# A change to a kernel

A Trainium2 kernel in Tile for eight cores. Each change is traced through the code before it is run; then its result is given, and at the end why.

## The reference

~~~python
import numpy as np
import jax
import jax.numpy as jnp
def _softmax(x, axis=-1):
    return jax.nn.softmax(x, axis=axis)
def _gelu(x):
    return jax.nn.gelu(x, approximate=True)
def _silu(x):
    return jax.nn.silu(x)
def _sigmoid(x):
    return jax.nn.sigmoid(x)
def _layernorm(x, axis=-1, eps=1e-05):
    m = jnp.mean(x, axis=axis, keepdims=True)
    v = jnp.var(x, axis=axis, keepdims=True)
    return (x - m) / jnp.sqrt(v + eps)
def _scatter_add(tgt, idx, src, axis=0):
    return tgt.at[idx].add(src)
def _segment_sum(src, seg, n):
    return jax.ops.segment_sum(src, seg, n)
kernel_name = 'mk_seq_preln_d1_jaxref_r8_f338ad'
def setup_float32(seed: int=0):
    np.random.seed(seed)
    _w = jnp.asarray
    def _L0_attn_setup():
        import jax, jax.numpy as jnp
        import numpy as np
        B, S, E, H, D = (4, 256, 128, 16, 64)
        def _large_negative_number(dtype):
            return jnp.asarray(-0.7 * jnp.finfo(dtype).max, dtype=dtype)
        key = jax.random.key(0)
        k1, k2, k3 = jax.random.split(key, 3)
        x = jax.random.normal(k1, (B, S, E), dtype=jnp.float32)
        qkv_w = jax.random.normal(k2, (E, H, 3 * D), dtype=jnp.float32) * (1.0 / np.sqrt(E))
        qkv_b = jnp.zeros((H, 3 * D), dtype=jnp.float32)
        out_w = jax.random.normal(k3, (H, D, E), dtype=jnp.float32) * (1.0 / np.sqrt(H * D))
        out_b = jnp.zeros((E,), dtype=jnp.float32)
        return {'x': x, 'qkv_w': qkv_w, 'qkv_b': qkv_b, 'out_w': out_w, 'out_b': out_b}
    _L0_attn_in = _L0_attn_setup()
    def _L0_ffn_setup():
        import jax, jax.numpy as jnp
        import numpy as np
        TOP_K = 2
        def _ffn(x, gw, uw, dw):
            return jax.nn.silu(x @ gw.T) * (x @ uw.T) @ dw.T
        key = jax.random.key(0)
        ks = jax.random.split(key, 8)
        w = lambda k, shape: jax.random.normal(k, shape, jnp.float32) * 0.02
        return dict(x=jax.random.normal(ks[0], (4, 256, 128), jnp.float32), gate_w=w(ks[1], (8, 128)), expert_gate=w(ks[2], (8, 352, 128)), expert_up=w(ks[3], (8, 352, 128)), expert_down=w(ks[4], (8, 128, 352)), shared_gate=w(ks[5], (352, 128)), shared_up=w(ks[6], (352, 128)), shared_down=w(ks[7], (128, 352)))
    _L0_ffn_in = _L0_ffn_setup()
    _d = {'L0_attn_x': _L0_attn_in['x'], 'L0_attn_qkv_w': _L0_attn_in['qkv_w'], 'L0_attn_qkv_b': _L0_attn_in['qkv_b'], 'L0_attn_out_w': _L0_attn_in['out_w'], 'L0_attn_out_b': _L0_attn_in['out_b'], 'L0_ffn_gate_w': _L0_ffn_in['gate_w'], 'L0_ffn_expert_gate': _L0_ffn_in['expert_gate'], 'L0_ffn_expert_up': _L0_ffn_in['expert_up'], 'L0_ffn_expert_down': _L0_ffn_in['expert_down'], 'L0_ffn_shared_gate': _L0_ffn_in['shared_gate'], 'L0_ffn_shared_up': _L0_ffn_in['shared_up'], 'L0_ffn_shared_down': _L0_ffn_in['shared_down']}
    _x0 = _d['L0_attn_x']
    _d['L0_attn_x'] = jax.random.normal(jax.random.fold_in(jax.random.key(0), 1), (1, 2048, 128), dtype=_x0.dtype)
    del _x0
    return _d
def reference_float32(L0_attn_x, L0_attn_qkv_w, L0_attn_qkv_b, L0_attn_out_w, L0_attn_out_b, L0_ffn_gate_w, L0_ffn_expert_gate, L0_ffn_expert_up, L0_ffn_expert_down, L0_ffn_shared_gate, L0_ffn_shared_up, L0_ffn_shared_down):
    def _L0_attn_ref(x, qkv_w, qkv_b, out_w, out_b):
        import jax, jax.numpy as jnp
        import numpy as np
        B, S, E, H, D = (4, 256, 128, 16, 64)
        def _large_negative_number(dtype):
            return jnp.asarray(-0.7 * jnp.finfo(dtype).max, dtype=dtype)
        qkv = jnp.einsum('bse,ehd->bshd', x, qkv_w) + qkv_b
        q, k, v = jnp.split(qkv, 3, axis=-1)
        logits = jnp.einsum('bqhd,bkhd->bhqk', q, k)
        logits = logits / jnp.sqrt(jnp.asarray(q.shape[-1], logits.dtype))
        mask = jnp.tril(jnp.ones((q.shape[1], q.shape[1]), dtype=jnp.bool_))
        logits = jnp.where(mask, logits, _large_negative_number(logits.dtype))
        probs = jax.nn.softmax(logits, axis=-1)
        attn = jnp.einsum('bhqk,bkhd->bqhd', probs, v)
        return jnp.einsum('bqhd,hde->bqe', attn, out_w) + out_b
    def _L0_ffn_ref(x, gate_w, expert_gate, expert_up, expert_down, shared_gate, shared_up, shared_down):
        import jax, jax.numpy as jnp
        import numpy as np
        TOP_K = 2
        def _ffn(x, gw, uw, dw):
            return jax.nn.silu(x @ gw.T) * (x @ uw.T) @ dw.T
        B, S, H = x.shape
        xf = x.reshape(-1, H)
        T = xf.shape[0]
        E = expert_gate.shape[0]
        shared = _ffn(xf, shared_gate, shared_up, shared_down)
        logits = xf @ gate_w.T
        probs = jax.nn.softmax(logits, axis=-1)
        topw, topi = jax.lax.top_k(probs, TOP_K)
        topw = topw / (topw.sum(-1, keepdims=True) + 1e-20)
        comb = jnp.zeros((T, E), xf.dtype).at[jnp.arange(T)[:, None], topi].add(topw)
        def body(acc, ws):
            gw, uw, dw, wcol = ws
            return (acc + _ffn(xf, gw, uw, dw) * wcol[:, None], None)
        routed, _ = jax.lax.scan(body, jnp.zeros_like(xf), (expert_gate, expert_up, expert_down, comb.T))
        return (shared + routed).reshape(B, S, H)
    x = L0_attn_x
    x = x + _L0_attn_ref(_layernorm(x, axis=-1), L0_attn_qkv_w, L0_attn_qkv_b, L0_attn_out_w, L0_attn_out_b)
    x = x + _L0_ffn_ref(_layernorm(x, axis=-1), L0_ffn_gate_w, L0_ffn_expert_gate, L0_ffn_expert_up, L0_ffn_expert_down, L0_ffn_shared_gate, L0_ffn_shared_up, L0_ffn_shared_down)
    return x
_drawn_inputs = setup_float32
def setup_float32(seed=0):
    import zlib
    import numpy as np
    out = dict(_drawn_inputs(seed))
    spreads = {'L0_attn_qkv_b': (0.0, 0.1), 'L0_attn_out_b': (0.0, 0.1)}
    factors = {'L0_ffn_gate_w': 8.0,
     'L0_ffn_expert_gate': 8.0,
     'L0_ffn_expert_up': 8.0,
     'L0_ffn_expert_down': 8.0,
     'L0_ffn_shared_gate': 5.962,
     'L0_ffn_shared_up': 5.923,
     'L0_ffn_shared_down': 5.963}
    for name, (base, spread) in spreads.items():
        noise = np.random.default_rng([zlib.crc32(name.encode()), seed]).standard_normal(out[name].shape)
        drawn = base * np.exp(spread * noise) if base else spread * noise
        out[name] = jnp.asarray(drawn.astype(out[name].dtype))
    for name, factor in factors.items():
        out[name] = (out[name] * factor).astype(out[name].dtype)
    return out
def setup_inputs():
    return {k: jnp.asarray(v).astype(jnp.bfloat16) for k, v in setup_float32(0).items()}
def reference(**inputs):
    out = reference_float32(**{k: v.astype(jnp.float32) for k, v in inputs.items()})
    return jax.tree.map(lambda v: v.astype(jnp.bfloat16), out)
~~~

## The kernel

This version passes the check below.

~~~python
from contextlib import ExitStack
from concourse import mybir
import concourse.bass as bass
BF = mybir.dt.bfloat16
HF = mybir.dt.float16
F32 = mybir.dt.float32
U32 = mybir.dt.uint32
ACT = mybir.ActivationFunctionType
ALU = mybir.AluOpType
ET = mybir.EngineType
W8 = ("core_a", "core_b", "hbm")
GRP = [list(range(8))]
def input_shard_spec():
    return {
        "L0_attn_qkv_w": (None, W8, None),
        "L0_attn_qkv_b": (W8, None),
        "L0_ffn_expert_gate": (W8, None, None),
        "L0_ffn_expert_up": (W8, None, None),
        "L0_ffn_expert_down": (W8, None, None),
    }
def kernel(tc, ins, outs):
    nc = tc.nc
    st = ExitStack()
    x = ins["L0_attn_x"]
    out = outs[0]
    V, A, PE, GP, SP = nc.vector, nc.scalar, nc.tensor, nc.gpsimd, nc.sync
    C_ = st.enter_context(tc.sbuf_pool(name="const", bufs=1))
    Wk = st.enter_context(tc.sbuf_pool(name="work", bufs=2))
    psM = st.enter_context(tc.psum_pool(name="psM", bufs=2))
    psS = st.enter_context(tc.psum_pool(name="psS", bufs=2))
    xnT = C_.tile([128, 2048], HF, name="xnT0")
    xnTc = [None] + [C_.tile([128, 8, 64], HF, name=f"xnT{c}") for c in (1, 2, 3)]
    recvA = C_.tile([128, 8, 128], HF, name="recvA")
    recv2 = C_.tile([128, 8, 64], HF, name="recv2")
    recv3 = C_.tile([128, 8, 64], HF, name="recv3")
    wall = C_.tile([128, 8, 1152], BF, name="wall")
    finA = C_.tile([128, 8, 128], BF, name="finA")
    fin2 = C_.tile([64, 8, 128], BF, name="fin2")
    fin3 = C_.tile([64, 8, 128], BF, name="fin3")
    sched = tc.manual_schedule(engines={ET.PE, ET.Activation, ET.DVE, ET.Pool, ET.SP})
    sched.__enter__()
    A.preload_act_table_set("natural_log_exp_and_others")
    x0 = C_.tile([128, 4, 128], BF, name="x0")
    xsrc = x[0, 0:512, :].rearrange("(t p) e -> p t e", p=128)
    wqkv = C_.tile([128, 3, 2, 64], BF, name="wqkv")
    bqn = C_.tile([3, 2, 64], BF, name="bqn")
    xo1 = C_.tile([64, 1, 128], BF, name="xo1")
    xo23 = C_.tile([128, 1, 128], BF, name="xo23")
    pidA = A.partition_id()
    own = lambda c, p: x[0, bass.ds(p * 64 + 512 * c, 64), :]
    A.dma_start(out=xo1[:, 0, :], in_=own(1, pidA))
    for i in range(2):
        SP.dma_start(out=x0[:, 2 * i:2 * i + 2, :], in_=xsrc[:, 2 * i:2 * i + 2, :])
    for h in range(2):
        SP.dma_start(out=wqkv[:, :, h, :], in_=ins["L0_attn_qkv_w"][:, h, :].rearrange("e (k d) -> e k d", k=3))
    SP.dma_start(out=bqn[:], in_=ins["L0_attn_qkv_b"][:, :].rearrange("h (k d) -> k h d", k=3))
    pidS = SP.partition_id()
    SP.dma_start(out=xo23[0:64, 0, :], in_=own(2, pidS))
    SP.dma_start(out=xo23[64:128, 0, :], in_=own(3, pidS))
    nat = {}
    for nm, pre in (("e", "L0_ffn_expert_"), ("s", "L0_ffn_shared_")):
        for k, w in enumerate(("gate", "up")):
            src = ins[pre + w]
            src = src[0, :, :] if nm == "e" else src[:, :]
            t = C_.tile([88, 4, 128], BF, name=f"nat_{nm}{w}")
            SP.dma_start(out=t[:], in_=src.rearrange("(b p) e -> p b e", p=88))
            nat[nm, k] = t
        src = ins[pre + "down"]
        src = src[0, :, :] if nm == "e" else src[:, :]
        t = C_.tile([128, 352], BF, name=f"nat_{nm}down")
        SP.dma_start(out=t[:], in_=src)
        nat[nm, 2] = t
    wo = C_.tile([128, 8, 128], BF, name="wo")
    SP.dma_start(out=wo[:], in_=ins["L0_attn_out_w"][:, :, :].rearrange("(r h) d e -> (h d) r e", h=2))
    gwn = C_.tile([8, 128], BF, name="gwn")
    SP.dma_start(out=gwn[:], in_=ins["L0_ffn_gate_w"][:, :])
    obb = C_.tile([128, 128], BF, name="obb")
    SP.dma_start(out=obb[:], in_=ins["L0_attn_out_b"][:].unsqueeze(0).to_broadcast([128, 128]))
    xo = C_.tile([128, 3, 128], BF, name="xo")
    for c in range(4):
        dst = xo[64 * c:64 * c + 64, 0, :] if c < 2 else xo[0:64, c - 1, :]
        SP.dma_start(out=dst, in_=own(c, pidS))
    warm = C_.tile([128, 512], BF, name="warm")
    V.memset(warm[:], 0.0)
    idh = C_.tile([128, 128], HF, name="idh")
    idb = C_.tile([128, 128], BF, name="idb")
    eps = C_.tile([128, 1], F32, name="eps")
    V.memset(eps[:], 1e-5)
    idf = C_.tile([128, 128], F32, name="idf")
    GP.memset(idf[:], 0.0)
    GP.affine_select(out=idf[:], in_=idf[:], pattern=[[-1, 128]], compare_op=ALU.not_equal, fill=1.0, base=0,
                     channel_multiplier=1)
    GP.tensor_copy(out=idh[:], in_=idf[:])
    GP.tensor_copy(out=idb[:], in_=idf[:])
    VA = C_.tile([128, 16, 2, 65], HF, name="VA")
    GP.memset(VA[:, :, :, 64:65], 1.0)
    mhalf = C_.tile([128, 2], F32, name="mhalf")
    GP.memset(mhalf[:], -0.5)
    wsh = C_.tile([128, 1152], BF, name="wsh")
    wmine = C_.tile([128, 1152], BF, name="wmine")
    GP.memset(wmine[:], 0.0)
    GP.memset(wsh[:], 0.0)
    iot = C_.tile([128, 8], F32, name="iot")
    GP.iota(iot[:], pattern=[[1, 8]], base=0, channel_multiplier=0, allow_small_or_imprecise_dtypes=True)
    cvec = C_.tile([128, 8], F32, name="cvec")
    GP.memset(cvec[:], 1e-20)
    GP.memset(cvec[:, 0:2], 1.0)
    cstack = ExitStack()
    cc = cstack.enter_context(tc.collective(
        replica_groups=GRP,
        shared_outs=[t[:] for t in (*xnTc[1:], recvA, recv2, recv3, wall, finA, fin2, fin3)], sems=11))
    sems = list(cc.sems)
    nsem = [0]
    def bcast(dst, src, **kw):
        k = nsem[0]
        nsem[0] += 1
        n = cc.remote_dma_broadcast_einops(dst, src, remote_sem=sems[k], **kw)
        cc.wait_inc(sems[k], n, acquire=[dst])
    wps = psM.tile([128, 512], F32, name="wps", tag="acc1", bufs=1)
    def warmup(n, w=128):
        for i in range(n):
            PE.matmul(wps[:, 0:w], lhsT=warm[:, 0:128], rhs=warm[:, 0:w], start=True, stop=True)
    def stats(src, mv, i, n=128):
        sts = Wk.tile([128, 6], F32, name="sts", bufs=4)
        V.bn_stats(out=sts[0:n, :], in_=src)
        V.bn_aggr(out=mv[0:n, i, :], in_=sts[0:n, :])
    def rstd_act(mv, rs, nt, n=128):
        lnv = Wk.tile([128, 4], F32, name="lnv", bufs=4)
        A.activation(out=lnv[0:n, 0:nt], in_=mv[0:n, 0:nt, 1], func=ACT.Ln, bias=eps[0:n, :])
        A.activation(out=rs[0:n, 0:nt], in_=lnv[0:n, 0:nt], func=ACT.Exp, scale=-0.5)
    def norm(eng, dst, src, mv, rs, i, n=128):
        eng.tensor_scalar(out=dst, in0=src, scalar1=mv[0:n, i, 0:1], scalar2=rs[0:n, i:i + 1], op0=ALU.subtract,
                          op1=ALU.mult)
    QT = C_.tile([128, 2048], HF, name="QT")
    KT = C_.tile([128, 2048], HF, name="KT")
    bq = C_.tile([128, 3], F32, name="bq")
    wq = [wqkv[:, k, :, :].rearrange("p h d -> p (h d)") for k in range(3)]
    def proj_k(cols, src):
        n = cols.stop - cols.start
        pk = psM.tile([128, 512], F32, name="pk", tag="misc")
        PE.matmul(pk[:, 0:n], lhsT=wq[1], rhs=src, start=True, stop=True)
        V.tensor_scalar_add(out=KT[:, cols], in0=pk[:, 0:n], scalar1=bq[:, 1:2])
    def proj_q(cols, src, act=False):
        n = cols.stop - cols.start
        pq = psM.tile([128, 512], F32, name="pq", tag="misc")
        PE.matmul(pq[:, 0:n], lhsT=wq[0], rhs=src, start=True, stop=True)
        if act:
            A.activation(out=QT[:, cols], in_=pq[:, 0:n], func=ACT.Identity, bias=bq[:, 0:1])
        else:
            V.tensor_scalar_add(out=QT[:, cols], in0=pq[:, 0:n], scalar1=bq[:, 0:1])
    def proj_v(t0, srcs):
        n = len(srcs)
        pv = psM.tile([128, 4, 2, 64], F32, name="pv", tag="misc")
        for i, s in enumerate(srcs):
            PE.matmul(pv[:, i, :, :], lhsT=s, rhs=wq[2], start=True, stop=True)
        V.tensor_copy(out=VA[:, t0:t0 + n, :, 0:64], in_=pv[:, 0:n])
    mv0 = C_.tile([128, 4, 2], F32, name="mv0")
    rs0 = C_.tile([128, 4], F32, name="rs0")
    mvo = C_.tile([128, 2, 2], F32, name="mvo")
    V.memset(mvo[:], 1.0)
    rso = C_.tile([128, 2], F32, name="rso")
    xn0 = C_.tile([128, 4, 128], HF, name="xn0")
    warmup(9, 512)
    for t in range(2):
        stats(x0[:, t, :], mv0, t)
    rstd_act(mv0[:, 0:2, :], rs0[:, 0:2], 2)
    for t in range(2, 4):
        stats(x0[:, t, :], mv0, t)
    rstd_act(mv0[:, 2:4, :], rs0[:, 2:4], 2)
    xno = C_.tile([128, 2, 128], HF, name="xno")
    xto = C_.tile([128, 2, 128], HF, name="xto")
    tps = []
    for i in range(2):
        for t in (2 * i, 2 * i + 1):
            norm(V, xn0[:, t, :], x0[:, t, :], mv0, rs0, t)
        if i == 0:
            stats(xo1[:, 0, :], mvo, 0, 64)
            rstd_act(mvo[:, 0:1, :], rso[:, 0:1], 1, 64)
        tp = psM.tile([128, 2, 128], HF, name="tp", tag="misc")
        for t in range(2):
            PE.transpose(tp[:, t, :], xn0[:, 2 * i + t, :], idh[:])
        warmup(3)
        tps.append(tp)
    norm(V, xno[0:64, 0, :], xo1[:, 0, :], mvo, rso, 0, 64)
    tpb = psM.tile([128, 3], BF, name="tpb", tag="acc0", bufs=1)
    PE.transpose(tpb[:], bqn[:].rearrange("p h d -> p (h d)"), idb[0:3, 0:3])
    V.tensor_copy(out=bq[:], in_=tpb[:])
    for i in range(2):
        A.copy(out=xnT[:, 256 * i:256 * i + 256], in_=tps[i][:].rearrange("p a b -> p (a b)"))
    def own_T(i):
        n = 64 if i == 0 else 128
        tp = psM.tile([128, 128], HF, name="tpo", tag="misc")
        PE.transpose(tp[:, 0:n], xno[0:n, i, :], idh[0:n, 0:n])
        V.tensor_copy(out=xto[:, i, 0:n], in_=tp[:, 0:n])
        for j, c in enumerate((1,) if i == 0 else (2, 3)):
            bcast(xnTc[c][:], xto[:, i, 64 * j:64 * j + 64], repeat="R p f -> S p R f")
    for i in range(2):
        t = psS.tile([128, 2, 512], F32, name="kq", tag="s")
        cols = slice(256 * i, 256 * i + 256)
        PE.matmul(t[:, 0, 0:256], lhsT=wq[1], rhs=xnT[:, cols], start=True, stop=True)
        PE.matmul(t[:, 1, 0:256], lhsT=wq[0], rhs=xnT[:, cols], start=True, stop=True)
        warmup(2)
        if i == 0:
            V.tensor_scalar_add(out=KT[:, cols], in0=t[:, 0, 0:256], scalar1=bq[:, 1:2])
            A.activation(out=QT[:, cols], in_=t[:, 1, 0:256], func=ACT.Identity, bias=bq[:, 0:1])
            own_T(0)
        else:
            V.tensor_scalar_add(out=QT[:, cols], in0=t[:, 1, 0:256], scalar1=bq[:, 0:1])
            V.tensor_scalar_add(out=KT[:, cols], in0=t[:, 0, 0:256], scalar1=bq[:, 1:2])
    warmup(6)
    def own23():
        stats(xo23[:, 0, :], mvo, 1)
        ve = C_.tile([128, 1], F32, name="veo")
        V.tensor_scalar_add(out=ve[:], in0=mvo[:, 1, 1:2], scalar1=1e-5)
        GP.tensor_tensor(out=rso[:, 1:2], in0=ve[:], in1=mhalf[:, 0:1], op=ALU.pow)
    def own23n():
        norm(V, xno[:, 1, :], xo23[:, 0, :], mvo, rso, 1)
    def xchunk(c):
        s = xnTc[c][:].rearrange("p r j -> p (r j)")
        return s
    def tri(c, half):
        k, qo = 4 * c + 2 * half, 256 * half
        segs = []
        for h in range(2):
            o = 128 + 384 * h
            segs += [(h, k, qo, 256, o), (h, k + 1, qo + 128, 128, o + 256)]
        return dict(c=c, segs=segs, lo=128, hi=896, mask=True)
    groups = []
    for c in range(4):
        gl = [tri(c, 0),
              dict(c=c, segs=[(h, 4 * c + i, 256, 256, 512 * h + 256 * i) for h in range(2) for i in range(2)], lo=0,
                   hi=1024, mask=False),
              tri(c, 1)]
        for kb in range(4 * c):
            gl.append(dict(c=c, segs=[(h, kb, 0, 512, 512 * h) for h in range(2)], lo=0, hi=1024, mask=False))
        gl[-1]["last"] = True
        groups += gl
    accs = [[None, None] for _ in range(4)]
    Pp = st.enter_context(tc.sbuf_pool(name="P", bufs=4))
    def emit_S(g):
        s = psS.tile([128, 1024], F32, name="s", tag="s")
        n = len(g["segs"]) // 2
        for i in range(n):
            for h in range(2):
                (hh, kb, qo, w, o) = g["segs"][h * n + i]
                PE.matmul(s[:, o:o + w], lhsT=KT[64 * h:64 * h + 64, 128 * kb:128 * kb + 128],
                          rhs=QT[64 * h:64 * h + 64, 512 * g["c"] + qo:512 * g["c"] + qo + w], start=True, stop=True)
        p = Pp.tile([128, 1024], BF, name="p")
        lo, hi = g["lo"], g["hi"]
        A.activation(out=p[:, lo:hi], in_=s[:, lo:hi], func=ACT.Exp, scale=0.125)
        if g["mask"]:
            for o in (128, 384):
                ap = p[:, 128:896].rearrange("p (h q) -> p h q", h=2)[:, :, o - 128:o]
                GP.affine_select(out=ap, in_=ap, pattern=[[0, 2], [1, 128]], compare_op=ALU.is_ge, fill=0.0, base=0,
                                 channel_multiplier=-1)
        g["p"] = p
    def emit_PV(g):
        c = g["c"]
        for (h, kb, qo, w, o) in g["segs"]:
            for i in range(w // 128):
                t = qo // 128 + i
                b = t // 2
                first = accs[c][b] is None
                if first:
                    accs[c][b] = psM.tile([128, 2, 2, 65], F32, name=f"acc{b}", tag=f"acc{b}", bufs=1)
                PE.matmul(accs[c][b][:, t % 2, h, :], lhsT=g["p"][:, o + 128 * i:o + 128 * i + 128],
                          rhs=VA[:, kb, h, :], start=first, stop=g.get("last", False), skip_group_check=True)
    Ons = {}
    def finish1(c):
        On = Wk.tile([128, 4, 128], HF, name="On")
        rc = Wk.tile([128, 2, 4], F32, name="rc")
        for i in range(2):
            a = accs[c][i]
            V.reciprocal(out=rc[:, i, :], in_=a[:, :, :, 64].rearrange("p a b -> p (a b)"))
            V.tensor_tensor(out=On[:, 2 * i:2 * i + 2, :].rearrange("p t (h d) -> p (t h) d", h=2),
                            in0=a[:, :, :, 0:64].rearrange("p t h d -> p (t h) d"),
                            in1=rc[:, i, :].unsqueeze(2).to_broadcast([128, 4, 64]), op=ALU.mult)
        Ons[c] = On
    def finish2(c):
        tp = psM.tile([128, 4, 128], HF, name="otp", tag="misc")
        for t in range(4):
            PE.transpose(tp[:, t, :], Ons[c][:, t, :], idh[:])
        snd = Wk.tile([128, 8, 64], HF, name="snd")
        V.tensor_scalar_add(out=snd[:].rearrange("p a b -> p (a b)"), in0=tp[:].rearrange("p a b -> p (a b)"),
                            scalar1=bq[:, 2:3])
        dst = (recvA[:, :, 0:64], recvA[:, :, 64:128], recv2[:], recv3[:])[c]
        bcast(dst, snd[:], rearrange="R p S f -> S p R f")
    gwT = C_.tile([128, 8], F32, name="gwT")
    def gate_w():
        ps = psM.tile([128, 8], BF, name="gtp", tag="misc")
        PE.transpose(ps[:], gwn[:], idb[0:8, 0:8])
        V.tensor_copy(out=gwT[:], in_=ps[:])
    def weights(nm, dst):
        ps = psM.tile([128, 2, 4, 88], BF, name="wtp", tag="misc")
        for k in range(2):
            for b in range(4):
                PE.transpose(ps[:, k, b, :], nat[nm, k][:, b, :], idb[0:88, 0:88])
        V.tensor_copy(out=dst[:, 0:768].rearrange("p (k f) -> p k f", k=2)[:, :, 0:352],
                      in_=ps[:].rearrange("p k b f -> p k (b f)"))
        ps2 = psM.tile([128, 3, 128], BF, name="wtp2", tag="misc")
        for b in range(3):
            n = 128 if b < 2 else 96
            PE.transpose(ps2[0:n, b, :], nat[nm, 2][:, 128 * b:128 * b + n], idb[:])
        V.tensor_copy(out=dst[:, 768:1024], in_=ps2[:, 0:2, :].rearrange("p a b -> p (a b)"))
        V.tensor_copy(out=dst[0:96, 1024:1152], in_=ps2[0:96, 2, :])
    xr = C_.tile([128, 3, 128], F32, name="xr")
    def residual():
        for k in range(3):
            n = 128 if k == 0 else 64
            GP.tensor_tensor(out=xr[0:n, k, :], in0=xo[0:n, k, :], in1=obb[0:n, :], op=ALU.add)
    NT = (128, 64, 64)
    S_ = [dict() for _ in range(3)]
    def oproj(k, split=True):
        n = NT[k]
        rv = (recvA, recv2, recv3)[k]
        ps = psM.tile([128, 128], F32, name="op", tag="misc")
        for r in range(8):
            PE.matmul(ps[0:n, :], lhsT=rv[:, r, :], rhs=wo[:, r, :], start=(r == 0), stop=(r == 7))
        y = C_.tile([128, 128], F32, name=f"y{k}")
        V.tensor_tensor(out=y[0:n, :], in0=ps[0:n, :], in1=xr[0:n, k, :], op=ALU.add)
        mv = C_.tile([128, 1, 2], F32, name=f"mvy{k}")
        stats(y[0:n, :], mv, 0, n)
        rs = C_.tile([128, 1], F32, name=f"rsy{k}")
        ve = C_.tile([128, 1], F32, name=f"vey{k}")
        V.tensor_scalar_add(out=ve[0:n, :], in0=mv[0:n, 0, 1:2], scalar1=1e-5)
        GP.tensor_tensor(out=rs[0:n, :], in0=ve[0:n, :], in1=mhalf[0:n, 0:1], op=ALU.pow)
        S_[k].update(y=y, mv=mv, rs=rs)
    def ln2(k):
        n = NT[k]
        x2f = C_.tile([128, 128], F32, name=f"x2f{k}")
        norm(V, x2f[0:n, :], S_[k]["y"][0:n, :], S_[k]["mv"], S_[k]["rs"], 0, n)
        S_[k].update(x2f=x2f)
        if k < 2:
            x2b = C_.tile([128, 128], BF, name=f"x2b{k}")
            GP.tensor_copy(out=x2b[0:n, :], in_=x2f[0:n, :])
            S_[k].update(x2b=x2b)
    def x2T(k):
        n = NT[k]
        x2f = S_[k]["x2f"]
        tp = psM.tile([128, 128], F32, name="x2t", tag="misc")
        PE.transpose(tp[:, 0:n], x2f[0:n, :], idf[0:n, 0:n])
        xTf = C_.tile([128, 128], F32, name=f"xTf{k}")
        xTb = C_.tile([128, 128], BF, name=f"xTb{k}")
        V.tensor_copy(out=xTb[:, 0:n], in_=tp[:, 0:n])
        if k < 2:
            V.tensor_copy(out=xTf[:, 0:n], in_=tp[:, 0:n])
        else:
            A.copy(out=xTf[:, 0:n], in_=tp[:, 0:n])
        S_[k].update(xTf=xTf, xTb=xTb)
    Tg = lambda k, nm, f, dt=F32: C_.tile([128, f], dt, name=f"{nm}{k}")
    def gating1(k):
        n = NT[k]
        ps = psM.tile([128, 8], F32, name="lg", tag="misc")
        PE.matmul(ps[0:n, :], lhsT=S_[k]["xTf"][:, 0:n], rhs=gwT[:], start=True, stop=True)
        lg, m8, dm, ix, ixf = Tg(k, "lgs", 8), Tg(k, "m8", 8), Tg(k, "dm", 8), Tg(k, "ix", 8, U32), Tg(k, "ixf", 2)
        V.tensor_copy(out=lg[0:n], in_=ps[0:n])
        V.max(out=m8[0:n], in_=lg[0:n])
        V.tensor_scalar(out=dm[0:n], in0=m8[0:n], scalar1=m8[0:n, 0:1], scalar2=None, op0=ALU.subtract)
        V.max_index(out=ix[0:n], in_max=m8[0:n], in_values=lg[0:n])
        V.tensor_copy(out=ixf[0:n], in_=ix[0:n, 0:2])
        oh = Tg(k, "oh", 8)
        V.tensor_scalar(out=oh[0:n], in0=iot[0:n], scalar1=ixf[0:n, 1:2], scalar2=None, op0=ALU.is_equal)
        S_[k].update(dm=dm, ixf=ixf, oh=oh)
    def gating2(k):
        n = NT[k]
        e8 = Tg(k, "e8", 8)
        if k < 2:
            A.activation(out=e8[0:n], in_=S_[k]["dm"][0:n], func=ACT.Exp)
        else:
            t, num, den = Tg(k, "th", 8), Tg(k, "num", 8), Tg(k, "den", 8)
            A.activation(out=t[0:n], in_=S_[k]["dm"][0:n], func=ACT.Tanh, scale=0.5)
            V.tensor_scalar(out=den[0:n], in0=t[0:n], scalar1=-1.0, scalar2=1.0, op0=ALU.mult, op1=ALU.add)
            V.tensor_scalar_add(out=num[0:n], in0=t[0:n], scalar1=1.0)
            V.reciprocal(out=den[0:n], in_=den[0:n])
            V.tensor_tensor(out=e8[0:n], in0=num[0:n], in1=den[0:n], op=ALU.mult)
        S_[k].update(e8=e8)
    def gating3(k):
        n = NT[k]
        e8, ixf, oh = S_[k]["e8"], S_[k]["ixf"], S_[k]["oh"]
        d, dd, rd = Tg(k, "d", 1), Tg(k, "dd", 8), Tg(k, "rd", 1)
        wa, wb, wc = Tg(k, "wa", 8), Tg(k, "wb", 8), Tg(k, "wc", 8, F32 if k == 2 else BF)
        V.scalar_tensor_tensor(out=dd[0:n], in0=e8[0:n], scalar=1.0, in1=cvec[0:n], op0=ALU.mult, op1=ALU.mult,
                               accum_out=d[0:n])
        V.tensor_scalar(out=wa[0:n], in0=iot[0:n], scalar1=ixf[0:n, 0:1], scalar2=e8[0:n, 0:1], op0=ALU.is_equal,
                        op1=ALU.mult)
        V.reciprocal(out=rd[0:n], in_=d[0:n])
        V.scalar_tensor_tensor(out=wb[0:n], in0=oh[0:n], scalar=e8[0:n, 1:2], in1=wa[0:n], op0=ALU.mult, op1=ALU.add)
        V.tensor_scalar_mul(out=wc[0:n], in0=wb[0:n], scalar1=rd[0:n])
        S_[k].update(wc=wc)
        if k == 2:
            return
        dg = C_.tile([128, 8, n], BF, name=f"dg{k}")
        eng = GP if k == 0 else V
        eng.tensor_tensor(out=dg[0:n], in0=idb[0:n, 0:n].unsqueeze(1).to_broadcast([n, 8, n]),
                          in1=wc[0:n].unsqueeze(2).to_broadcast([n, 8, n]), op=ALU.mult)
        S_[k].update(dg=dg)
    def scaled(k, i):
        n = NT[k]
        if i == 0:
            S_[k]["xw"] = C_.tile([128, 8, n], BF, name=f"xw{k}")
        step = 512 // n
        e0 = step * i
        px = psM.tile([128, step, n], F32, name="px", tag="misc")
        PE.matmul(px[:], lhsT=S_[k]["x2b"][0:n, :], rhs=S_[k]["dg"][0:n, e0:e0 + step, :], start=True, stop=True)
        V.tensor_copy(out=S_[k]["xw"][:, e0:e0 + step, :], in_=px[:])
    W = lambda e, lo, n: wsh[:, lo:lo + n] if e == 8 else wall[:, e, lo:lo + n]
    BL = [(e, b) for e in [8] + list(range(8)) for b in range(3)]
    US = [C_.tile([128, 27, NT[k]], BF, name=f"us{k}") for k in range(2)]
    def up(k, i0):
        n = NT[k]
        step = 512 // n
        bl = BL[i0:i0 + step]
        pu = psM.tile([128, step, n], F32, name="pu", tag="misc")
        for i, (e, b) in enumerate(bl):
            PE.matmul(pu[:, i, :], lhsT=W(e, 384 + 128 * b, 128),
                      rhs=S_[k]["xTb"][:, 0:n] if e == 8 else S_[k]["xw"][:, e, :], start=True, stop=True)
        V.tensor_copy(out=US[k][:, i0:i0 + len(bl), :], in_=pu[:, 0:len(bl), :])
    def gate(k, i0):
        n = NT[k]
        step = 1024 // n
        bl = BL[i0:i0 + step]
        m = len(bl)
        g = psS.tile([128, step, n], F32, name="g", tag="s")
        for i, (e, b) in enumerate(bl):
            PE.matmul(g[:, i, :], lhsT=W(e, 128 * b, 128), rhs=S_[k]["xTb"][:, 0:n], start=True, stop=True)
        sl = Wk.tile([128, step, n], BF, name="sl", tag="sl", bufs=3)
        A.activation(out=sl[:, 0:m, :], in_=g[:, 0:m, :], func=ACT.Silu)
        return sl, m
    def hmul(k, i0, sl, m):
        n = NT[k]
        h = Wk.tile([128, 1024 // n, n], BF, name="h", tag="h", bufs=3)
        V.tensor_tensor(out=h[:, 0:m, :], in0=sl[:, 0:m, :], in1=US[k][:, i0:i0 + m, :], op=ALU.mult)
        return h
    def down(k, i0, h, m):
        n = NT[k]
        for i in range(m):
            e, b = BL[i0 + i]
            PE.matmul(py[0:n, k, :], lhsT=h[:, i, :], rhs=W(e, 768 + 128 * b, 128), start=(i0 + i == 0),
                      stop=(i0 + i == 26), skip_group_check=True)
    def out_store(k):
        n = NT[k]
        o = C_.tile([128, 128], BF, name=f"o{k}")
        V.tensor_tensor(out=o[0:n, :], in0=py[0:n, k, :], in1=S_[k]["y"][0:n, :], op=ALU.add)
        fin = (finA, fin2, fin3)[k]
        bcast(fin[:], o[0:n, :], repeat="R p f -> S p R f")
        if k == 0:
            for c in range(2):
                SP.dma_start(out=out[0, 512 * c:512 * c + 512, :].rearrange("(r j) e -> j r e", r=8),
                             in_=fin[64 * c:64 * c + 64, :, :])
        else:
            c = k + 1
            SP.dma_start(out=out[0, 512 * c:512 * c + 512, :].rearrange("(r j) e -> j r e", r=8), in_=fin[:])
    extras = {}
    def add(step, fn, *a):
        extras.setdefault(step, []).append(lambda: fn(*a))
    cs = lambda c: slice(512 * c, 512 * c + 512)
    pieces = lambda c: [xchunk(c)[:, 128 * i:128 * i + 128] for i in range(4)]
    add(0, proj_v, 0, [xnT[:, 0:128], xnT[:, 128:256]])
    add(0, proj_v, 2, [xnT[:, 256:384], xnT[:, 384:512]])
    add(0, warmup, 6)
    add(1, lambda: proj_k(cs(1), xchunk(1)))
    add(1, lambda: proj_q(cs(1), xchunk(1), act=True))
    add(1, own23)
    add(2, own23n)
    add(3, weights, "e", wmine)
    add(3, lambda: proj_v(4, pieces(1)))
    add(4, own_T, 1)
    add(5, lambda: bcast(wall[:], wmine[:], repeat="R p f -> S p R f"))
    add(5, finish2, 0)
    add(6, lambda: proj_k(cs(2), xchunk(2)))
    add(7, lambda: proj_q(cs(2), xchunk(2)))
    add(8, lambda: proj_v(8, pieces(2)))
    add(9, gate_w)
    add(9, residual)
    add(12, finish2, 1)
    add(13, lambda: proj_k(cs(3), xchunk(3)))
    add(14, lambda: proj_q(cs(3), xchunk(3)))
    add(15, oproj, 0)
    add(16, lambda: proj_v(12, pieces(3)))
    add(17, ln2, 0)
    add(18, weights, "s", wsh)
    add(18, x2T, 0)
    add(19, gating1, 0)
    add(20, gating2, 0)
    add(21, gating3, 0)
    add(23, finish2, 2)
    add(24, scaled, 0, 0)
    add(25, scaled, 0, 1)
    add(26, oproj, 1)
    add(27, ln2, 1)
    add(28, x2T, 1)
    add(29, gating1, 1)
    add(30, gating2, 1)
    add(31, gating3, 1)
    add(33, scaled, 1, 0)
    for j, sp in enumerate((26, 27, 28, 29, 30, 31, 32)):
        add(sp, up, 0, 4 * j)
    for j, sp in enumerate((34, 34, 35, 35)):
        add(sp, up, 1, 8 * j)
    N = len(groups)
    k, n = 2, 64
    T2 = S_[2]
    for i in range(N + 2):
        if i < N:
            emit_S(groups[i])
        if i == N:
            A.preload_act_table_set("silu_and_others")
            q0 = gate(0, 0)
        if i >= 2:
            g = groups[i - 2]
            emit_PV(g)
            if g.get("last"):
                finish1(g["c"])
        for fn in extras.get(i, []):
            fn()
    py = psM.tile([128, 3, 128], F32, name="py", tag="acc0", bufs=1)
    q1 = gate(0, 8)
    finish2(3)
    q2 = gate(0, 16)
    h0 = hmul(0, 0, *q0)
    down(0, 0, h0, 8)
    h1 = hmul(0, 8, *q1)
    q3 = gate(0, 24)
    oproj(2)
    down(0, 8, h1, 8)
    q4 = gate(1, 0)
    ln2(2)
    h2 = hmul(0, 16, *q2)
    x2T(2)
    down(0, 16, h2, 8)
    q5 = gate(1, 16)
    def g3(i0):
        bl = BL[i0:i0 + 8]
        m = len(bl)
        s = psS.tile([128, 2, 8, n], F32, name="gu", tag="s")
        for i, (e, b) in enumerate(bl):
            PE.matmul(s[:, 0, i, :], lhsT=W(e, 128 * b, 128), rhs=T2["xTb"][:, 0:n], start=True, stop=True)
        sl = Wk.tile([128, 8, n], BF, name="sl3", tag="sl3", bufs=4)
        A.activation(out=sl[:, 0:m, :], in_=s[:, 0, 0:m, :], func=ACT.Silu)
        for i, (e, b) in enumerate(bl):
            PE.matmul(s[:, 1, i, :], lhsT=W(e, 384 + 128 * b, 128), rhs=T2["xTb"][:, 0:n], start=True, stop=True)
        return s, sl, m
    def h3(q):
        s, sl, m = q
        h = Wk.tile([128, 8, n], BF, name="h3", tag="h3", bufs=4)
        V.tensor_tensor(out=h[:, 0:m, :], in0=sl[:, 0:m, :], in1=s[:, 1, 0:m, :], op=ALU.mult)
        return h
    D = [psM.tile([128, 4, 128], F32, name="D0", tag="acc1", bufs=1), None]
    Ds = C_.tile([64, 8, 128], BF, name="Ds")
    def down3(i0, h):
        for i in range(len(BL[i0:i0 + 8])):
            e, b = BL[i0 + i]
            if e == 8:
                dst, first = py[0:n, 2, :], b == 0
            else:
                dst, first = D[e // 4][0:n, e % 4, :], (e % 4 == 0 and b == 0)
            PE.matmul(dst, lhsT=h[:, i, :], rhs=W(e, 768 + 128 * b, 128), start=first, stop=(e < 8 and b == 2),
                      skip_group_check=True)
    def scale(e):
        src, w = D[e // 4][0:n, e % 4, :], T2["wc"][0:n, e:e + 1]
        if e % 2:
            V.tensor_scalar_mul(out=Ds[:, e, :], in0=src, scalar1=w)
        else:
            A.activation(out=Ds[:, e, :], in_=src, func=ACT.Copy, scale=w)
    def combine(e):
        PE.matmul(py[0:n, 2, :], lhsT=idb[0:n, 0:n], rhs=Ds[:, e, :], start=False, stop=(e == 7),
                  skip_group_check=True)
    h3_ = hmul(0, 24, *q3)
    gating1(2)
    h4 = hmul(1, 0, *q4)
    down(0, 24, h3_, 3)
    qa = g3(0)
    down(1, 0, h4, 16)
    h5 = hmul(1, 16, *q5)
    qb = g3(8)
    ha = h3(qa)
    down(1, 16, h5, 11)
    gating2(2)
    down3(0, ha)
    hb = h3(qb)
    qc = g3(16)
    out_store(0)
    out_store(1)
    D[1] = psM.tile([128, 4, 128], F32, name="D1", tag="misc")
    down3(8, hb)
    qd = g3(24)
    gating3(2)
    hc = h3(qc)
    for e in range(4):
        scale(e)
    down3(16, hc)
    hd = h3(qd)
    down3(24, hd)
    for e in range(4, 8):
        scale(e)
    for e in range(8):
        combine(e)
    out_store(2)
    sched.__exit__(None, None, None)
    cstack.close()
    st.close()
~~~

## The check

Each version is built for the chip and then run in the instruction-level simulator with its race detector on. The run must end, and the outputs must be finite and agree with the reference within bounds. A version can fail by a data race, a semaphore race, a deadlock, NaN or inf, wrong values, a read of memory that it has not written, or a refusal by the build. The simulator fills memory that was never written with NaN and refuses most reads of bytes that still belong to an earlier tile. Tile gives a tile its slot at its first write; tiles of one tag take their slots in the order in which the code first writes them, while other ready work may be reordered; a deadlock over slots is found when the kernel is built. The race detector takes semaphore waits and drains, with what follows from them, as order. Queue order serves between TensorE's matmuls and transposes, except in the row-tile case below; on another engine it does not order a compute instruction's write after an earlier compute instruction's read, whatever the distance. It also counts as data races, when nothing orders them, two engines on one PSUM bank and 32-partition quadrant, reads included; two matmuls from different row tiles of one tiling mode into one bank and quadrant; and two Pool instructions in which different Q7 cores both read or both write the same 16 partitions, the cores being counted from each operand's start partition. A wait on an engine's compute instruction covers its earlier compute instructions. Most reads of SBUF or PSUM bytes last written under another tensor's name are refused, padding included.

## Change 1, to the kernel above

~~~diff
--- before.py
+++ after.py
@@ -102,6 +102,11 @@
     GP.memset(wsh[:], 0.0)
     iot = C_.tile([128, 8], F32, name="iot")
     GP.iota(iot[:], pattern=[[1, 8]], base=0, channel_multiplier=0, allow_small_or_imprecise_dtypes=True)
+    iot2 = C_.tile([128, 8], F32, name="iot2")
+    GP.tensor_copy(out=iot2[0:64, :], in_=iot[0:64, :])
+    GP.tensor_scalar(out=iot2[64:128, :], in0=iot[64:128, :], scalar1=4.0, scalar2=None, op0=ALU.add)
+    id2 = C_.tile([128, 64], BF, name="id2")
+    GP.tensor_tensor(out=id2[:], in0=idb[:, 0:64], in1=idb[:, 64:128], op=ALU.add)
     cvec = C_.tile([128, 8], F32, name="cvec")
     GP.memset(cvec[:], 1e-20)
     GP.memset(cvec[:, 0:2], 1.0)
@@ -256,24 +261,23 @@
         g["p"] = p
     def emit_PV(g):
         c = g["c"]
-        for (h, kb, qo, w, o) in g["segs"]:
-            for i in range(w // 128):
-                t = qo // 128 + i
-                b = t // 2
-                first = accs[c][b] is None
-                if first:
-                    accs[c][b] = psM.tile([128, 2, 2, 65], F32, name=f"acc{b}", tag=f"acc{b}", bufs=1)
-                PE.matmul(accs[c][b][:, t % 2, h, :], lhsT=g["p"][:, o + 128 * i:o + 128 * i + 128],
-                          rhs=VA[:, kb, h, :], start=first, stop=g.get("last", False), skip_group_check=True)
+        todo = [(qo // 128 + i, h, kb, o + 128 * i) for (h, kb, qo, w, o) in g["segs"] for i in range(w // 128)]
+        for (t, h, kb, o) in sorted(todo, key=lambda z: (z[0] // 2, z[2])):
+            b = t // 2
+            first = accs[c][b] is None
+            if first:
+                accs[c][b] = psM.tile([128, 2, 2, 65], F32, name=f"acc{b}", tag=f"acc{b}", bufs=1)
+            PE.matmul(accs[c][b][:, t % 2, h, :], lhsT=g["p"][:, o:o + 128],
+                      rhs=VA[:, kb, h, :], start=first, stop=g.get("last", False), skip_group_check=True)
     Ons = {}
     def finish1(c):
         On = Wk.tile([128, 4, 128], HF, name="On")
         rc = Wk.tile([128, 2, 4], F32, name="rc")
         for i in range(2):
-            a = accs[c][i]
-            V.reciprocal(out=rc[:, i, :], in_=a[:, :, :, 64].rearrange("p a b -> p (a b)"))
+            V.reciprocal(out=rc[:, i, :], in_=accs[c][i][:, :, :, 64].rearrange("p a b -> p (a b)"))
+        for i in range(2):
             V.tensor_tensor(out=On[:, 2 * i:2 * i + 2, :].rearrange("p t (h d) -> p (t h) d", h=2),
-                            in0=a[:, :, :, 0:64].rearrange("p t h d -> p (t h) d"),
+                            in0=accs[c][i][:, :, :, 0:64].rearrange("p t h d -> p (t h) d"),
                             in1=rc[:, i, :].unsqueeze(2).to_broadcast([128, 4, 64]), op=ALU.mult)
         Ons[c] = On
     def finish2(c):
@@ -345,12 +349,12 @@
         if k < 2:
             V.tensor_copy(out=xTf[:, 0:n], in_=tp[:, 0:n])
         else:
-            A.copy(out=xTf[:, 0:n], in_=tp[:, 0:n])
+            A.copy(out=xTf[:].rearrange("p (a b) -> p a b", a=2), in_=tp[:, 0:n].unsqueeze(1).to_broadcast([128, 2, n]))
         S_[k].update(xTf=xTf, xTb=xTb)
     Tg = lambda k, nm, f, dt=F32: C_.tile([128, f], dt, name=f"{nm}{k}")
     def gating1(k):
-        n = NT[k]
-        ps = psM.tile([128, 8], F32, name="lg", tag="misc")
+        n = NT[k] if k < 2 else 128
+        ps = psM.tile([128, 8], F32, name="lg", tag="misc" if k < 2 else "acc1", bufs=2 if k < 2 else 1)
         PE.matmul(ps[0:n, :], lhsT=S_[k]["xTf"][:, 0:n], rhs=gwT[:], start=True, stop=True)
         lg, m8, dm, ix, ixf = Tg(k, "lgs", 8), Tg(k, "m8", 8), Tg(k, "dm", 8), Tg(k, "ix", 8, U32), Tg(k, "ixf", 2)
         V.tensor_copy(out=lg[0:n], in_=ps[0:n])
@@ -359,10 +363,10 @@
         V.max_index(out=ix[0:n], in_max=m8[0:n], in_values=lg[0:n])
         V.tensor_copy(out=ixf[0:n], in_=ix[0:n, 0:2])
         oh = Tg(k, "oh", 8)
-        V.tensor_scalar(out=oh[0:n], in0=iot[0:n], scalar1=ixf[0:n, 1:2], scalar2=None, op0=ALU.is_equal)
+        V.tensor_scalar(out=oh[0:n], in0=(iot if k < 2 else iot2)[0:n], scalar1=ixf[0:n, 1:2], scalar2=None, op0=ALU.is_equal)
         S_[k].update(dm=dm, ixf=ixf, oh=oh)
     def gating2(k):
-        n = NT[k]
+        n = NT[k] if k < 2 else 128
         e8 = Tg(k, "e8", 8)
         if k < 2:
             A.activation(out=e8[0:n], in_=S_[k]["dm"][0:n], func=ACT.Exp)
@@ -375,13 +379,13 @@
             V.tensor_tensor(out=e8[0:n], in0=num[0:n], in1=den[0:n], op=ALU.mult)
         S_[k].update(e8=e8)
     def gating3(k):
-        n = NT[k]
+        n = NT[k] if k < 2 else 128
         e8, ixf, oh = S_[k]["e8"], S_[k]["ixf"], S_[k]["oh"]
         d, dd, rd = Tg(k, "d", 1), Tg(k, "dd", 8), Tg(k, "rd", 1)
         wa, wb, wc = Tg(k, "wa", 8), Tg(k, "wb", 8), Tg(k, "wc", 8, F32 if k == 2 else BF)
         V.scalar_tensor_tensor(out=dd[0:n], in0=e8[0:n], scalar=1.0, in1=cvec[0:n], op0=ALU.mult, op1=ALU.mult,
                                accum_out=d[0:n])
-        V.tensor_scalar(out=wa[0:n], in0=iot[0:n], scalar1=ixf[0:n, 0:1], scalar2=e8[0:n, 0:1], op0=ALU.is_equal,
+        V.tensor_scalar(out=wa[0:n], in0=(iot if k < 2 else iot2)[0:n], scalar1=ixf[0:n, 0:1], scalar2=e8[0:n, 0:1], op0=ALU.is_equal,
                         op1=ALU.mult)
         V.reciprocal(out=rd[0:n], in_=d[0:n])
         V.scalar_tensor_tensor(out=wb[0:n], in0=oh[0:n], scalar=e8[0:n, 1:2], in1=wa[0:n], op0=ALU.mult, op1=ALU.add)
@@ -426,10 +430,10 @@
         sl = Wk.tile([128, step, n], BF, name="sl", tag="sl", bufs=3)
         A.activation(out=sl[:, 0:m, :], in_=g[:, 0:m, :], func=ACT.Silu)
         return sl, m
-    def hmul(k, i0, sl, m):
+    def hmul(k, i0, sl, m, eng=V):
         n = NT[k]
         h = Wk.tile([128, 1024 // n, n], BF, name="h", tag="h", bufs=3)
-        V.tensor_tensor(out=h[:, 0:m, :], in0=sl[:, 0:m, :], in1=US[k][:, i0:i0 + m, :], op=ALU.mult)
+        eng.tensor_tensor(out=h[:, 0:m, :], in0=sl[:, 0:m, :], in1=US[k][:, i0:i0 + m, :], op=ALU.mult)
         return h
     def down(k, i0, h, m):
         n = NT[k]
@@ -437,10 +441,11 @@
             e, b = BL[i0 + i]
             PE.matmul(py[0:n, k, :], lhsT=h[:, i, :], rhs=W(e, 768 + 128 * b, 128), start=(i0 + i == 0),
                       stop=(i0 + i == 26), skip_group_check=True)
-    def out_store(k):
-        n = NT[k]
+    def out_store(k, src=None):
+        n = NT[k]
+        src = py[0:n, k, :] if src is None else src[:]
         o = C_.tile([128, 128], BF, name=f"o{k}")
-        V.tensor_tensor(out=o[0:n, :], in0=py[0:n, k, :], in1=S_[k]["y"][0:n, :], op=ALU.add)
+        V.tensor_tensor(out=o[0:n, :], in0=src, in1=S_[k]["y"][0:n, :], op=ALU.add)
         fin = (finA, fin2, fin3)[k]
         bcast(fin[:], o[0:n, :], repeat="R p f -> S p R f")
         if k == 0:
@@ -500,101 +505,119 @@
     N = len(groups)
     k, n = 2, 64
     T2 = S_[2]
-    for i in range(N + 2):
-        if i < N:
+    starts = [0, 3, 10, 21, N]
+    batches = [list(range(j, min(j + 2, starts[c + 1]))) for c in range(4) for j in range(starts[c], starts[c + 1], 2)]
+    prev = []
+    for bt in batches + [[]]:
+        for i in bt:
             emit_S(groups[i])
-        if i == N:
+        if not bt:
             A.preload_act_table_set("silu_and_others")
             q0 = gate(0, 0)
-        if i >= 2:
-            g = groups[i - 2]
-            emit_PV(g)
-            if g.get("last"):
-                finish1(g["c"])
-        for fn in extras.get(i, []):
-            fn()
+        for j in prev:
+            emit_PV(groups[j])
+            if groups[j].get("last"):
+                finish1(groups[j]["c"])
+            for fn in extras.get(j + 2, []):
+                fn()
+        if not prev:
+            for j in (0, 1):
+                for fn in extras.get(j, []):
+                    fn()
+        prev = bt
     py = psM.tile([128, 3, 128], F32, name="py", tag="acc0", bufs=1)
     q1 = gate(0, 8)
     finish2(3)
     q2 = gate(0, 16)
     h0 = hmul(0, 0, *q0)
-    down(0, 0, h0, 8)
     h1 = hmul(0, 8, *q1)
     q3 = gate(0, 24)
+    down(0, 0, h0, 8)
     oproj(2)
+    q4 = gate(1, 0)
     down(0, 8, h1, 8)
-    q4 = gate(1, 0)
+    h2 = hmul(0, 16, *q2)
     ln2(2)
-    h2 = hmul(0, 16, *q2)
+    q5 = gate(1, 16)
+    down(0, 16, h2, 8)
     x2T(2)
-    down(0, 16, h2, 8)
-    q5 = gate(1, 16)
-    def g3(i0):
+    h3_ = hmul(0, 24, *q3)
+    h4 = hmul(1, 0, *q4, eng=GP)
+    h5 = hmul(1, 16, *q5, eng=GP)
+    def downT(i0, h, m):
+        for i in range(m):
+            e, b = BL[i0 + i]
+            PE.matmul(py[:, 1, 0:64], lhsT=W(e, 768 + 128 * b, 128), rhs=h[:, i, :], start=(i0 + i == 0),
+                      stop=(i0 + i == 26), skip_group_check=True)
+    xTb2 = T2["xTb"][:, 0:n]
+    def g3(s, j0, j1, i0):
+        for i in range(i0 + j0, i0 + j1):
+            e, b = BL[i]
+            PE.matmul(s[:, i - i0, :], lhsT=W(e, 128 * b, 128), rhs=xTb2, start=True, stop=True)
+        sl = Wk.tile([128, 8, n], BF, name="sl3", tag="sl3", bufs=4)
+        A.activation(out=sl[:, 0:j1 - j0, :], in_=s[:, j0:j1, :], func=ACT.Silu)
+        return sl, j1 - j0
+    def u3(i0):
         bl = BL[i0:i0 + 8]
-        m = len(bl)
-        s = psS.tile([128, 2, 8, n], F32, name="gu", tag="s")
+        s = psM.tile([128, 8, n], F32, name="u3", tag="misc")
         for i, (e, b) in enumerate(bl):
-            PE.matmul(s[:, 0, i, :], lhsT=W(e, 128 * b, 128), rhs=T2["xTb"][:, 0:n], start=True, stop=True)
-        sl = Wk.tile([128, 8, n], BF, name="sl3", tag="sl3", bufs=4)
-        A.activation(out=sl[:, 0:m, :], in_=s[:, 0, 0:m, :], func=ACT.Silu)
-        for i, (e, b) in enumerate(bl):
-            PE.matmul(s[:, 1, i, :], lhsT=W(e, 384 + 128 * b, 128), rhs=T2["xTb"][:, 0:n], start=True, stop=True)
-        return s, sl, m
-    def h3(q):
-        s, sl, m = q
+            PE.matmul(s[:, i, :], lhsT=W(e, 384 + 128 * b, 128), rhs=xTb2, start=True, stop=True)
+        return s
+    def h3(q, s):
+        sl, m = q
         h = Wk.tile([128, 8, n], BF, name="h3", tag="h3", bufs=4)
-        V.tensor_tensor(out=h[:, 0:m, :], in0=sl[:, 0:m, :], in1=s[:, 1, 0:m, :], op=ALU.mult)
+        V.tensor_tensor(out=h[:, 0:m, :], in0=sl[:, 0:m, :], in1=s[:, 0:m, :], op=ALU.mult)
         return h
-    D = [psM.tile([128, 4, 128], F32, name="D0", tag="acc1", bufs=1), None]
-    Ds = C_.tile([64, 8, 128], BF, name="Ds")
+    Ds = C_.tile([128, 4, 128], BF, name="Ds")
     def down3(i0, h):
         for i in range(len(BL[i0:i0 + 8])):
             e, b = BL[i0 + i]
             if e == 8:
                 dst, first = py[0:n, 2, :], b == 0
             else:
-                dst, first = D[e // 4][0:n, e % 4, :], (e % 4 == 0 and b == 0)
+                p = 64 * (e // 4)
+                dst, first = D[p:p + n, e % 4, :], (e % 4 == 0 and b == 0)
             PE.matmul(dst, lhsT=h[:, i, :], rhs=W(e, 768 + 128 * b, 128), start=first, stop=(e < 8 and b == 2),
                       skip_group_check=True)
-    def scale(e):
-        src, w = D[e // 4][0:n, e % 4, :], T2["wc"][0:n, e:e + 1]
-        if e % 2:
-            V.tensor_scalar_mul(out=Ds[:, e, :], in0=src, scalar1=w)
+    ga = psS.tile([128, 16, n], F32, name="ga", tag="s")
+    gb = psS.tile([128, 16, n], F32, name="gb", tag="s")
+    qa = g3(ga, 0, 8, 0)
+    gating1(2)
+    ua = u3(0)
+    qb = g3(ga, 8, 16, 0)
+    ub = u3(8)
+    down(0, 24, h3_, 3)
+    ha = h3(qa, ua)
+    gating2(2)
+    qc = g3(gb, 0, 8, 16)
+    qd = g3(gb, 8, 11, 16)
+    D = psM.tile([128, 4, 128], F32, name="D", tag="acc1", bufs=1)
+    hb = h3(qb, ub)
+    gating3(2)
+    uc = u3(16)
+    down3(0, ha)
+    out_store(0)
+    downT(0, h4, 16)
+    ud = u3(24)
+    down3(8, hb)
+    hc = h3(qc, uc)
+    hd = h3(qd, ud)
+    downT(16, h5, 11)
+    down3(16, hc)
+    down3(24, hd)
+    yT = C_.tile([128, 64], F32, name="yT")
+    A.copy(out=yT[:], in_=py[:, 1, 0:64])
+    pyt = psM.tile([64, 128], F32, name="pyt", tag="misc")
+    PE.transpose(pyt[:], yT[:], idf[:])
+    out_store(1, pyt)
+    for j in range(4):
+        w = T2["wc"][:, j:j + 1]
+        if j % 2:
+            V.tensor_scalar_mul(out=Ds[:, j, :], in0=D[:, j, :], scalar1=w)
         else:
-            A.activation(out=Ds[:, e, :], in_=src, func=ACT.Copy, scale=w)
-    def combine(e):
-        PE.matmul(py[0:n, 2, :], lhsT=idb[0:n, 0:n], rhs=Ds[:, e, :], start=False, stop=(e == 7),
-                  skip_group_check=True)
-    h3_ = hmul(0, 24, *q3)
-    gating1(2)
-    h4 = hmul(1, 0, *q4)
-    down(0, 24, h3_, 3)
-    qa = g3(0)
-    down(1, 0, h4, 16)
-    h5 = hmul(1, 16, *q5)
-    qb = g3(8)
-    ha = h3(qa)
-    down(1, 16, h5, 11)
-    gating2(2)
-    down3(0, ha)
-    hb = h3(qb)
-    qc = g3(16)
-    out_store(0)
-    out_store(1)
-    D[1] = psM.tile([128, 4, 128], F32, name="D1", tag="misc")
-    down3(8, hb)
-    qd = g3(24)
-    gating3(2)
-    hc = h3(qc)
-    for e in range(4):
-        scale(e)
-    down3(16, hc)
-    hd = h3(qd)
-    down3(24, hd)
-    for e in range(4, 8):
-        scale(e)
-    for e in range(8):
-        combine(e)
+            A.activation(out=Ds[:, j, :], in_=D[:, j, :], func=ACT.Copy, scale=w)
+    for j in range(4):
+        PE.matmul(py[0:n, 2, :], lhsT=id2[:], rhs=Ds[:, j, :], start=False, stop=(j == 3), skip_group_check=True)
     out_store(2)
     sched.__exit__(None, None, None)
     cstack.close()
~~~

### Trace

1. Hunks in diff order.
 - Constants: new `iot2` (Pool writes partitions 0-63 and 64-127 separately) and `id2` (Pool add of two halves of `idb`).
 - `emit_PV`: segments sorted by accumulator bank. `finish1`: both reciprocals ahead of both multiplies.
 - `x2T(2)`: the ScalarE copy doubles 64 columns into 128. `gating1/2/3(2)`: 128 rows; `lg` moves to tag `acc1`, and `iot2` replaces `iot`.
 - `hmul` gains `eng`; `out_store` gains `src`.
 - Main loop: batches of two groups per chunk, extras keyed by `j + 2`.
 - Tail: `downT` writes a transposed product into `py[:, 1, 0:64]`; `g3` uses psS tiles `ga`, `gb`; `u3` uses `misc`; `D` becomes one bank with experts 4-7 on partitions 64-127; `yT`/`pyt` transpose back; combining uses `id2`. The order of `down3` and the k=1 product changes.

2. Constants. Do Pool cores collide? `iot[64:128]` is read by cores 0-3 counted from partition 64, while `iota` wrote those partitions with cores 4-7. That is a write followed by a read, a dependency between tracked tiles for which a wait is generated. `id2[p, m]` is 1 for p = m and p = m + 64. `iot2` is wholly written before VectorE reads it. Likely closed.

3. Loop by hand. Group counts are 3, 7, 11 and 15, so `starts` is 0, 3, 10, 21, 36. First trip: S(0), S(1), then extras 0 and 1, which include `warmup` on `wps` before any PV takes `acc1`. Second trip, batch [2]: S(2), PV(0), extras 2, PV(1), extras 3. Middle trip, batch [10, 11] with prev [9]: K and Q of chunk 2 came from extras 6 and 7 at j = 4 and 5, earlier. Chunk 3's come at j = 11 and 12, before S(21). Last trip, batch []: `gate(0, 0)`, PV(35), `finish1(3)`, extras 37.
   `proj_v(4)` runs at j = 1, before PV(3). `finish2(0)` runs at j = 3, after `finish1(0)` at j = 2; `finish2(1)` at 10 follows 9, and `finish2(2)` at 21 follows 20. No read precedes its write.
   The P pool holds two previous and two current tiles, exactly 4. Each `s` tile is released by its own Exp.

4. `emit_PV`: does the sort break the starts? Each `acc{b}` has its own bank, and `first` is evaluated in the sorted order, so the first matmul issued in each bank still carries start. Later regions there find clear bits and overwrite once. Holds.

5. Gating with 128 rows: `xTf` now has all 128 columns written by the ScalarE copy (2 × 64, the input repeating with step 0), so rows 64-127 of `lg` duplicate rows 0-63. On those rows `iot2` holds j + 4, so `wc[:, 0:4]` gives experts 0-3 below and 4-7 above. This matches `p = 64 * (e // 4)` in `down3`. `lg` takes `acc1` after `finish1(3)` has read the old accumulator, and VectorE reads it before `D` is first written. No gap.

6. Slots in the tail.
   - `h`, three bufs: `h3_` follows `down` of h0; h4 follows `down` of h1; h5 follows `down` of h2.
   - `sl`, three bufs: q3 follows h0, q4 follows h1, q5 follows h2.
   - `misc`: ua, ub, then uc after `ha` has read ua, ud after `hb` has read ub, then `pyt` after `hc`.
   - psS: `ga` and `gb` follow the silus of q4 and q5.
   Every reuse comes after the last use in written order, so no cycle is seen. GpSimd's operands for h4 and h5 are `sl`, `US` and `h`, all SBUF. Legal.

7. `D`: experts 0-3 write partitions 0-63 and experts 4-7 write 64-127 of one bank. Does one start clear the other's bits? The starts are at e = 0 and e = 4, with M = 64, covering quadrants 0-1 and 2-3. The Trainium skill, in "PSUM — Partial Sum Buffer", makes a start clear the whole 2 KiB bank, but only on the quadrants the output touches. They are disjoint, so these groups survive.

8. `py`: 3 × 128 fp32 = 1536 bytes, one bank for k = 0, 1, 2. Are its starts now interleaved? PE order in the new text:
   - `down(0, 24, h3_, 3)` ends k = 0.
   - `down3(0, ha)`: indices 0, 1, 2 are e = 8 and write `py[0:n, 2, :]`, with start at b == 0 only. The shared-expert sum stands there, bits set in quadrants 0-1.
   - `out_store(0)`: VectorE reads k = 0; bits untouched.
   - `downT(0, h4, 16)`: its first matmul writes `py[:, 1, 0:64]` with `start=(i0 + i == 0)`, true for i0 = 0, i = 0.
   The output covers 128 partitions, so this start clears the bits of the whole bank on all four quadrants, the columns of `py[0:64, 2, :]` included. The data remain, the bits do not.

9. Does anything set those bits again before the combine? `downT`'s 27 matmuls touch only columns 128-191 of the bank (slot 1, 0:64). `down3(8)`, `down3(16)` and `down3(24)` have no e = 8 block: indices 8-26 are e = 1 to 7, all to `D`. `pyt` is in another bank.
   The combine then issues four matmuls into `py[0:n, 2, :]` with `start=False`. At j = 0 the bits are clear, so it overwrites the shared-expert sum; j = 1, 2, 3 add. `out_store(2)` stores y plus the routed part alone.

10. Was that so before? The older order ran `down(1, 0, h4, 16)` and `down(1, 16, h5, 11)` ahead of `down3(0, ha)`. The k = 1 start therefore preceded the k = 2 group, and the k = 2 start cleared only bits of finished sums. The change inverts exactly that. Could PE reorder it back? PE is in the manual schedule, and the skill's TensorE page has MATMULs start and complete in program order. `skip_group_check=True` stands on these matmuls, so a group check is not evidently in the way.

11. Remaining: `yT` transposed through `idf` gives a [64, 128] tile matching `src[:]`; `Ds` is written on all 128 partitions before `id2` sums the halves. The broadcasts still number 11 in the same order.

12. Weighing: nothing earlier stands as a race, deadlock or unwritten read. The lost shared-expert term is certain on every schedule. It concerns chunk 3, 512 of 2048 tokens, each losing a whole FFN branch whose weights were scaled up by about 6. The results are finite, so the forecast is wrong values.

Verdict before the run: it gives wrong values (chance of passing: 4 in 100).

### Result

The version gave wrong values.

~~~text
AssertionError: relative error 2.174828e-01 > 2e-2
assert 0.21748282241360542 < 0.02
~~~

## Trying a fix

Steps 8 and 9 found this fault: the first matmul of `downT` has a start that clears the written-bits of `py[0:64, 2, :]`, so the combine overwrites the shared-expert sum. That fits 0.217 against 0.02. `downT` must begin without a bank-wide start.

~~~diff
--- before.py
+++ after.py
@@ -548,5 +548,5 @@
         for i in range(m):
             e, b = BL[i0 + i]
-            PE.matmul(py[:, 1, 0:64], lhsT=W(e, 768 + 128 * b, 128), rhs=h[:, i, :], start=(i0 + i == 0),
+            PE.matmul(py[:, 1, 0:64], lhsT=W(e, 768 + 128 * b, 128), rhs=h[:, i, :], start=False,
                       stop=(i0 + i == 26), skip_group_check=True)
     xTb2 = T2["xTb"][:, 0:n]
~~~

The k = 0 start covered 128 partitions and cleared all four quadrants of the bank. Nothing sets columns 128-191 before `downT`, so its first matmul overwrites and the rest add, while slot 2 keeps its bits. `emit_PV` already relies on this for its later regions. No slot, count or order changes. The remaining risk is a second fault in the new gating, `D` or `pyt` hidden behind the wrong values; a trace by hand finds none. Chance of passing: 90 in 100.

The patched version passed the check.

The pass confirms that `start=False` in `downT` is enough. No line but that flag differs, so the error beyond the bound came from that start; the patched version was not run on a chip. It cures the fault, adds no order and gives up no part of the change. The `e == 8` start may stay: `down(0, 24, h3_, 3)` has ended k = 0 before it, and k = 1 has not begun.

## Why change 1 failed

The deciding rule is in the Trainium skill's "PSUM — Partial Sum Buffer": a matmul's start clears the bits, not the data, of the whole 2 KiB bank in every quadrant it writes, and a later matmul without a start overwrites where the bit is clear. In the earlier kernel both `down(1, ...)` calls preceded `down3(0, ha)`, so no start fell inside k = 2's open group. A chip would lose the same term without an error, by that page.

The trace in hindsight. The forecast was right, and steps 8 and 9 decided it. Step 10's open doubt, whether a group check might refuse the matmuls, is settled: the build went through and the run reached the comparison.

To carry over. When a change reorders accumulation groups that share a PSUM bank, list every start in that bank in TensorE issue order with the quadrants it writes, and check that none that shares a quadrant with a group falls between that group's first matmul and its last accumulating one.
